# A change to a kernel

A Trainium2 kernel in raw Bass. Each change is traced through the code before it is run; then its result is given, and at the end why.

## The inputs

From the reference program:

~~~python
kernel_name = 'mk_adaln_attn_ffn_d1_seqx_r8_ba4d8b'
~~~

The reference program's inputs, by name, type and shape:

~~~text
x: float32 [8, 128, 512]
itok_B_0_23: int32 [8]
itok_B_4_50: int32 [8]
L0_cond_W: float32 [512, 512]
L0_cond_b: float32 [512]
L0_cond_lora_As: float32 [32, 512, 16]
L0_cond_lora_Bs: float32 [32, 16, 512]
L0_attn_scales_q: float32 [4, 4096]
L0_attn_scales_k: float32 [4, 1024]
L0_attn_scales_v: float32 [4, 1024]
L0_attn_scales_o: float32 [32, 512]
L0_attn_qw_q: int32 [512, 4096]
L0_attn_qw_k: int32 [512, 1024]
L0_attn_qw_v: int32 [512, 1024]
L0_attn_qw_o: int32 [4096, 512]
L0_cond2_A: float32 [64, 512, 16]
L0_cond2_B: float32 [64, 16, 512]
L0_ffn_gamma: float32 [512]
L0_ffn_beta: float32 [512]
L0_ffn_w1: float32 [512, 512]
L0_ffn_b1: float32 [512]
L0_ffn_w3: float32 [512, 512]
L0_ffn_b3: float32 [512]
~~~

## The kernel

This version passes the check below. Parts that the changes do not touch are left out, as marked.

~~~python
import concourse.bass as bass
from concourse import mybir
from contextlib import ExitStack
import numpy as np
F32 = mybir.dt.float32
F32R = mybir.dt.float32r
BF16 = mybir.dt.bfloat16
I32 = mybir.dt.int32
ALU = mybir.AluOpType
ACT = mybir.ActivationFunctionType
AX = mybir.AxisListType
P = 128
B = 8
D = 512
T = B * P
C = D // P
NH, NKV = 32, 8
REP = NH // NKV
R = 16
HALF = T // 2
HB = B // 2
ZERO = 8.0
SCALE = float(1.0 / np.sqrt(np.float32(P)))
MASKED = -3.0e38
MAGIC = 12582912.0
QMAX = 127.0
EPS = 1e-5
TINY = 1e-8
K_ID, K_COS, K_SIN, K_TRI, K_ONE, K_BLK, K_END = 0, P, 2 * P, 3 * P, 4 * P, 5 * P, 5 * P + B
def shape_constants():
    t = np.zeros((P, K_END), np.float32)
    t[:, K_ID:K_ID + P] = np.eye(P, dtype=np.float32)
    inv = (np.float32(1.0) / np.power(np.float32(10000.0), np.arange(0, P, 2, dtype=np.float32) / np.float32(P)))
    ang = (np.arange(P, dtype=np.float32)[None, :] * inv.astype(np.float32)[:, None]).astype(np.float32)
    t[:, K_COS:K_COS + P] = np.concatenate([np.cos(ang), np.cos(ang)], 0)
    t[:, K_SIN:K_SIN + P] = np.concatenate([-np.sin(ang), np.sin(ang)], 0)
    t[:, K_TRI:K_TRI + P] = np.where(np.arange(P)[:, None] >= np.arange(P)[None, :], 0.0, MASKED)
    t[:, K_ONE:K_ONE + P] = 1.0
    t[:, K_BLK:K_BLK + B] = np.arange(P)[:, None] // R == np.arange(B)[None, :]
    return t
def build(nc, x, ids_a, ids_b, W, bias, lora_a, lora_b, sc_q, sc_k, sc_v, sc_o, qw_q, qw_k, qw_v, qw_o,
          low_a, low_b, gamma, beta, w1, b1, w3, b3, out):
    const_dram = nc.inline_tensor(shape_constants(), name="shape_constants").ap()
    ctx = ExitStack()
    with ctx:
        ctx.enter_context(nc.allow_non_contiguous_dma(reason="a bias of 512 values, one per partition"))
        def sb(name, shape, dt=F32):
            return ctx.enter_context(nc.sbuf_tensor(name, shape, dt))
        def sem(name):
            return ctx.enter_context(nc.semaphore(name))
        consts = sb("consts", [P, K_END])
        ident, ones = consts[:, K_ID:K_ID + P], consts[:, K_ONE:K_ONE + P]
        cos, sin = consts[:, K_COS:K_COS + P], consts[:, K_SIN:K_SIN + P]
        low_mask = consts[:, K_BLK:K_BLK + B]
        ident_b = sb("ident_b", [P, P], BF16)
# ... lines 56 to 72 left out
        raw_q = sb("raw_q", [P, 2, HALF])
        raw_kv = sb("raw_kv", [P, 2, HALF])
        swap_q = sb("swap_q", [P, 2, HALF])
        swap_k = sb("swap_k", [P, 2, HALF])
        rope_c = sb("rope_c", [P, 2, HALF])
        rope_s = sb("rope_s", [P, 2, HALF])
        probs = sb("probs", [P, 2, 2, HALF])
        probsT = sb("probsT", [P, 2, HALF])
# ... lines 81 to 95 left out
        WT = sb("WT", [P, C, D])
# ... lines 97 to 99 left out
        x_nat = [o_part[:, b // 3, b % 3, :] for b in range(6)] + [v_flat[:, 0:D], v_flat[:, D:2 * D]]
        W_nat = [raw_q[:, 0, :], raw_q[:, 1, :], raw_kv[:, 0, :], raw_kv[:, 1, :]]
        lA = qT[:, 0, 0:C * P].rearrange("p (c n) -> p c n", c=C)
        lB = qT[:, 0, C * P:C * P + D]
# ... lines 104 to 108 left out
        diag = probsT[:, :, :]
        sc_nat = rope_c[:, 0, :]
        so_nat = rope_c[0:NH, 1, :]
        low_h = kT[:, :]
        q_flat = qT[:, :, :].rearrange("p a (b i) -> p (a b) i", i=D)
        y_ln = [o_part[:, b // 3, b % 3, :] for b in range(6)] + [v_flat[:, 0:D], v_flat[:, D:2 * D]]
        resid = [q_flat[:, b, :] for b in range(4)] + [WT[:, b, :] for b in range(4)]
        y_tmp, y_h, y_g, y_out = raw_q, rope_c, rope_s, probsT
        y_q = w_q
        y_qT = sb("y_qT", [P, 2, 2, C, P], BF16)
# ... lines 119 to 126 left out
        banks = [ctx.enter_context(nc.psum_tensor(f"bank{n}", [P, HALF], F32)) for n in range(8)]
# ... lines 128 to 145 left out
        proj_done, first_group, groups_added = sem("proj_done"), sem("first_group"), sem("groups_added")
        swapped_q, swapped_k = sem("swapped_q"), sem("swapped_k")
        cos_done, sin_done, roped = sem("cos_done"), sem("sin_done"), sem("roped")
        wkv_made, wq_made, wo_made, scales_set = sem("wkv_made"), sem("wq_made"), sem("wo_made"), sem("scales_set")
        vT_done, v_kept = sem("vT_done"), sem("v_kept")
# ... lines 151 to 158 left out
        resT_done, res_kept = sem("resT_done"), sem("res_kept")
        affine_half, affine_done = sem("affine_half"), sem("affine_done")
        yq_made = [sem("y1q_made"), sem("y2q_made")]
        yT_done = [sem("y1T_done"), sem("y2T_done")]
        yT_kept = [sem("y1T_kept"), sem("y2T_kept")]
        ff_done = [sem("ff1_done"), sem("ff2_done")]
        ff_scaled = [sem("ff1_scaled"), sem("ff2_scaled")]
        b1_added, gelu_done = sem("b1_added"), sem("gelu_done")
        res_half, out_made = sem("res_half"), sem("out_made")
        K, V = "k", "v"
        UNITS_0, UNITS_G, ROPES_0, ROPES_G = 8, 12, 6, 10
        def pairs_of_prologue():
            return [(K, 0, 0), (0, 2, 2), (1, 4, 4), (V, 6, None)]
        def pairs_of(g, h, last):
            u, r = UNITS_0 + UNITS_G * g, ROPES_0 + ROPES_G * g
            if last and h >= 2:
                return []
            pairs = {0: [(2, u, r)], 1: [(3, u + 2, r + 2), (K, u + 4, r + 6)],
                     2: [(0, u + 6, r + 4)], 3: [(1, u + 8, r + 8), (V, u + 10, None)]}[h]
            return pairs[:1] if last else pairs
        def over_groups(eng, body):
            body(0, True, False)
            with eng.Fori(1, NKV - 1) as g:
                body(g, False, False)
            body(NKV - 1, False, True)
        def wait(eng, s, n):
            if not isinstance(n, int) or n > 0:
                eng.wait_ge(s, n)
        half = [slice(0, HALF), slice(HALF, T)]
        def raw(kind):
            return raw_kv if kind in (K, V) else raw_q
        def ropes_before(kind, g):
            return ROPES_0 + ROPES_G * g + {2: -2, 3: 0, 0: 2, 1: 4, V: 6}[kind]
        def seq(b):
            return slice(b * P, (b + 1) * P)
        def per_seq(ap):
            return ap.rearrange("p (b n) -> p b n", b=HB)
        def on_each_seq(table):
            return table.unsqueeze(1).broadcast_to([P, HB, P])
        block = ctx.enter_context(nc.Block())
        @block.sync
        def _(sp):
            for b in range(B):
                ia = sp.value_load(ids_a[b:b + 1].unsqueeze(0), min_val=0, max_val=lora_a.shape[0] - 1)
                sp.dma_start(lA[:, :, b * R:(b + 1) * R],
                             lora_a[bass.ds(ia, 1), :, :].rearrange("a (c p) r -> p (a c) r", p=P)).then_inc(d_la, 16)
                sp.dma_start(lB[b * R:(b + 1) * R, :],
                             lora_b[bass.ds(ia, 1), :, :].rearrange("a r o -> (a r) o")).then_inc(d_la, 16)
            def load_kv(g):
                wait(sp, wkv_made, 2 * g)
                for j, w in enumerate((qw_k, qw_v)):
                    sp.dma_start(wkv_i[:, j, :, :], w[:, bass.ds(g * P, P)].rearrange("(c p) n -> p c n", p=P)).then_inc(d_wkv, 16)
            def load_q(g):
                wait(sp, wq_made, REP * g)
                sp.dma_start(wq_i[:, :, :], qw_q[:, bass.ds(g * REP * P, REP * P)].rearrange("(c p) n -> p c n", p=P)).then_inc(d_wq, 16)
            def load_output(g, h):
                m = REP * g + h
                wait(sp, wo_made, m - 1)
                sp.dma_start(wo_i[:, h % 2, :], qw_o[bass.ds(m * P, P), :]).then_inc(d_wo[h % 2], 16)
            load_kv(0)
            load_q(0)
            for b in range(B):
                ib = sp.value_load(ids_b[b:b + 1].unsqueeze(0), min_val=0, max_val=low_a.shape[0] - 1)
                sp.dma_start(nA[:, :, b * R:(b + 1) * R],
                             low_a[bass.ds(ib, 1), :, :].rearrange("a (c p) r -> p (a c) r", p=P)).then_inc(d_na, 16)
                sp.dma_start(nB[b * R:(b + 1) * R, :],
                             low_b[bass.ds(ib, 1), :, :].rearrange("a r i -> (a r) i")).then_inc(d_na, 16)
            for m, row in enumerate((gamma, beta, b1, b3)):
                sp.dma_start(rows[:, m, :], row.partition_broadcast(P)).then_inc(d_rows, 16)
            load_output(0, 0)
            load_output(0, 1)
            def swap(kind, u, before):
                into, done = (swap_k, swapped_k) if kind == K else (swap_q, swapped_q)
                if before is not None:
                    sp.wait_ge(sin_done, before + 2)
                sp.wait_ge(groups_added, 3 * (u + 2))
                for a, b in ((0, P // 2), (P // 2, 0)):
                    sp.dma_start(into[a:a + P // 2, :, :], raw(kind)[b:b + P // 2, :, :]).then_inc(done, 16)
            swap(K, 0, None)
            swap(0, 2, None)
            swap(1, 4, 2)
            load_kv(1)
            load_q(1)
            def body(g, first, last):
                for h in range(REP):
                    pairs = pairs_of(g, h, last)
                    for kind, u, _ in pairs:
                        if kind == K:
                            swap(K, u, 0 if first else ROPES_0 + ROPES_G * (g - 1) + 6)
                        elif kind != V:
                            swap(kind, u, ropes_before(kind, g))
                    if h < 2 or not last:
                        load_output(g + h // 2, (h + 2) % REP)
                    if not last and not isinstance(g, int) or first:
                        if h == 1:
                            load_kv(g + 2)
                        if h == 3:
                            load_q(g + 2)
            body(0, True, False)
            with sp.Fori(1, NKV - 2) as g:
                body(g, False, False)
            body(NKV - 2, False, False)
            body(NKV - 1, False, True)
            for b in range(B):
                sp.wait_ge(out_made, b + 1)
                sp.dma_start(out[b, :, :], y_out[:, b % 2, :]).then_inc(d_out[b % 2], 16)
            for s in d_out:
                sp.wait_ge(s, 16 * (B // 2))
        @block.gpsimd
        def _(pool):
            def set_kv_scales(g):
                for j in range(2):
                    pool.tensor_copy(sc_now[:, REP + j:REP + j + 1, :],
                                     sc_cols[:, bass.ds(NH + NKV * j + g, 1), :]).then_inc(scales_set, 1)
            def set_q_scales(g):
                pool.tensor_copy(sc_now[:, 0:REP, :], sc_cols[:, bass.ds(g * REP, REP), :]).then_inc(scales_set, 1)
            def rope_adds(kind, r, target, free):
                for f in range(2):
                    pool.wait_ge(cos_done, r + f + 1)
                    pool.wait_ge(sin_done, r + f + 1)
                    free(f)
                    pool.tensor_tensor(target[:, half[f]], rope_c[:, f, :], rope_s[:, f, :], ALU.add).then_inc(roped, 1)
            def normalise(n, par, f):
                pool.wait_ge(inv_done, 2 * n + f + 1)
                pr = per_seq(probs[:, par, f, :])
                pool.tensor_tensor(pr, pr, rowinv[:, f, :].unsqueeze(2).broadcast_to([P, HB, P]), ALU.mult).then_inc(probs_done, 1)
            def add_output(n, f):
                unit = 2 * (n - 1) + f
                for c in range(C - 1):
                    pool.wait_ge(o_scaled, 3 * unit + c + 1)
                    wait(pool, o_added, 3 * (unit - 2) + c + 1)
                    a = accT[:, c, half[f]]
                    pool.tensor_tensor(a, a, o_part[:, f, c, :], ALU.add).then_inc(o_added, 1)
            def set_output_scales(n, h):
                wait(pool, o_scaled, 6 * (n - 1))
                wait(pool, o_direct, 2 * (n - 1))
                pool.tensor_copy(so_now[:, h % 2:h % 2 + 1, :], so_cols[:, bass.ds(n, 1), :]).then_inc(so_set, 1)
            pool.wait_ge(scT_kept, 4)
            set_kv_scales(0)
            set_q_scales(0)
            rope_adds(K, 0, kT, lambda f: pool.wait_ge(lin_done, 2 * C))
            rope_adds(0, 2, qT[:, 0, :], lambda f: pool.wait_ge(lin_done, 2 * C))
            rope_adds(1, 4, qT[:, 1, :], lambda f: pool.wait_ge(lowT_done, 2))
            for f in range(2):
                normalise(0, 0, f)
            def body(g, first, last):
                for h in range(REP):
                    n = REP * g + h
                    pairs = pairs_of(g, h, last)
                    ahead = not (last and h == 3)
                    if ahead:
                        normalise(n + 1, (h + 1) % 2, 0)
                    if pairs:
                        kind, u, r = pairs[0]
                        rope_adds(kind, r, qT[:, kind % 2, :], lambda f: pool.wait_ge(scores_done, 2 * n + f + 1))
                    done = UNITS_0 + UNITS_G * g
                    if h == 0 and not last:
                        pool.wait_ge(groups_added, 3 * done)
                        pool.wait_ge(first_group, done)
                        set_kv_scales(g + 1)
                    if h == 1 and not last:
                        pool.wait_ge(groups_added, 3 * (done + 4))
                        pool.wait_ge(first_group, done + 4)
                        set_q_scales(g + 1)
                    if h == 2 and not last:
                        rope_adds(K, r + 2, kT, lambda f: pool.wait_ge(scores_done, 2 * (n + 1) + f + 1))
                    if not (first and h == 0):
                        add_output(n, 0)
                    if ahead:
                        normalise(n + 1, (h + 1) % 2, 1)
                    if not (first and h == 0):
                        add_output(n, 1)
                    set_output_scales(n, h)
            over_groups(pool, body)
            for f in range(2):
                add_output(NH, f)
            pool.wait_ge(d_rows, 64)
            for i in range(B + 4):
                if i < B:
                    pool.wait_ge(ln_done, i + 1)
                    pool.tensor_tensor(y_ln[i], y_ln[i], rows[:, 0, :], ALU.mult).then_inc(affine_half, 1)
                    pool.wait_ge(affine_half, i + 1)
                    pool.tensor_tensor(y_ln[i], y_ln[i], rows[:, 1, :], ALU.add).then_inc(affine_done, 1)
                if 2 <= i < B + 2:
                    b = i - 2
                    pool.wait_ge(ff_scaled[0], b + 1)
                    pool.tensor_tensor(y_h[:, b % 2, :], y_h[:, b % 2, :], rows[:, 2, :], ALU.add).then_inc(b1_added, 1)
                if i >= 4:
                    b = i - 4
                    pool.wait_ge(res_kept, b + 1)
                    if b == 0:
                        pool.wait_ge(ffrow_kept, 2)
                    pool.tensor_tensor(resid[b], resid[b], rows[:, 3, :], ALU.add).then_inc(res_half, 1)
                    pool.wait_ge(res_half, b + 1)
                    pool.wait_ge(ff_scaled[1], b + 1)
                    if b >= 2:
                        pool.wait_ge(d_out[b % 2], 16 * (b // 2))
                    pool.tensor_tensor(y_out[:, b % 2, :], probs[:, 0, b % 2, :], resid[b], ALU.add).then_inc(out_made, 1)
        @block.scalar
        def _(act):
# ... lines 359 to 371 left out
            def load_ff(k):
                m, c = ff_w[k]
                act.dma_start(w_nat[:, k % 2, :], (w1, w3)[m][seq(c), :]).then_inc(d_ff[k % 2], 16)
# ... lines 375 to 383 left out
            for k in range(2 * C):
                c, f = k // 2, k % 2
                act.wait_ge(lin_done, k + 1)
                act.activation(h_hi[:, c, half[f]], banks[k % 4][:, :], ACT.Identity, bias=bias_col[:, c:c + 1]).then_inc(hi_made, 1)
                m, oc = ff_w[k]
                act.wait_ge(ffT_done, k + 1)
# ... lines 390 to 401 left out
            def dequant(dst, src, made):
                act.activation(dst, src, ACT.Copy, bias=-ZERO).then_inc(made, 1)
            def dequant_kv(g, j):
                act.wait_ge(d_wkv, 32 * g + 32)
                dequant(wkv[:, j, :, :], wkv_i[:, j, :, :], wkv_made)
            def dequant_q(g, slot):
                act.wait_ge(d_wq, 16 * g + 16)
                dequant(wq[:, slot, :, :], wq_i[:, :, slot * P:(slot + 1) * P], wq_made)
            def scale_of(kind):
                return {K: REP, V: REP + 1}.get(kind, kind)
            def first(kind, u, f, free):
                free(f)
                act.wait_ge(proj_done, 4 * (u + f) + 1)
                act.activation(raw(kind)[:, f, :], proj_bank[0][:, :], ACT.Copy,
                               scale=sc_now[:, scale_of(kind), 0:1]).then_inc(first_group, 1)
            def after_rope(r):
                def free(f):
                    act.wait_ge(cos_done, r + f + 1)
                    act.wait_ge(sin_done, r + f + 1)
                return free
            def after_v(turned):
                return lambda f: act.wait_ge(vT_done, turned + f + 1)
            def exps(n, par, f):
                act.wait_ge(negmax_done, 2 * n + f + 1)
                for b in range(HB):
                    e = act.activation(probs[:, par, f, seq(b)], score_bank[f][:, seq(b)], ACT.Exp,
                                       bias=negmax[:, f, b:b + 1], scale=SCALE, accum_out=rowsum[:, par, f, b:b + 1])
                e.then_inc(exp_done, 1)
            def keep_values(turned):
                for f in range(2):
                    act.wait_ge(vT_done, turned + f + 1)
                    act.activation(v_now[:, HB * f:HB * f + HB, :], per_seq(flow_bank[f][:, :]), ACT.Copy).then_inc(v_kept, 1)
            def keep_context(n, h, f):
                act.wait_ge(pv_done, 2 * n + f + 1)
                wait(act, o_done, 8 * (n - 2) + 4 * f + 4)
                act.activation(ctx_hi[:, h % 2, half[f]], flow_bank[f][:, :], ACT.Copy).then_inc(ctx_kept, 1)
            def scale_output(n, h, f):
                unit = 2 * (n - 1) + f
                act.wait_ge(so_set, n)
                for c in range(C - 1):
                    act.wait_ge(o_done, 4 * unit + c + 1)
                    wait(act, o_added, 3 * (unit - 2) + c + 1)
                    act.activation(o_part[:, f, c, :], proj_bank[c][:, :], ACT.Copy,
                                   scale=so_now[:, (h - 1) % 2, c:c + 1]).then_inc(o_scaled, 1)
            dequant_kv(0, 0)
            dequant_q(0, 0)
            dequant_kv(0, 1)
            for slot in range(1, REP):
                dequant_q(0, slot)
            act.wait_ge(scales_set, 3)
            nothing = lambda f: None
            for (kind, u, r), free in zip(pairs_of_prologue(), (nothing, nothing, after_rope(2), after_rope(0))):
                for f in range(2):
                    first(kind, u, f, free)
            for f in range(2):
                exps(0, 0, f)
            def body(g, first_body, last):
                for h in range(REP):
                    n = REP * g + h
                    pairs = pairs_of(g, h, last)
                    def project(pair, f):
                        kind, u, r = pair
                        if kind == K:
                            act.wait_ge(scales_set, 3 * (g + 1) + 2)
                        if kind == 0:
                            act.wait_ge(scales_set, 3 * (g + 2))
                        first(kind, u, f, after_v(2 * g) if kind == K else after_rope(ropes_before(kind, g)))
                    after_first = not (first_body and h == 0)
                    ahead = not (last and h == 3)
                    def keep_turned(f):
                        act.wait_ge(probsT_done, 2 * n + f + 1)
                        act.activation(probsT[:, f, :], flow_bank[f][:, :], ACT.Copy).then_inc(probsT_kept, 1)
                    if pairs:
                        project(pairs[0], 0)
                    act.wait_ge(d_wo[h % 2], 16 * (2 * g + h // 2 + 1))
                    wait(act, o_done, 8 * (n - 1))
                    dequant(wo[:, h % 2, :], wo_i[:, h % 2, :], wo_made)
                    if not last:
                        used = 4 * (UNITS_0 + UNITS_G * g)
                        if h == 0:
                            act.wait_ge(proj_done, used)
                            dequant_kv(g + 1, 0)
                            dequant_q(g + 1, 0)
                        if h == 1:
                            dequant_kv(g + 1, 1)
                            dequant_q(g + 1, 1)
                        if h == 2:
                            act.wait_ge(proj_done, used + 8)
                            dequant_q(g + 1, 2)
                        if h == 3:
                            act.wait_ge(proj_done, used + 16)
                            dequant_q(g + 1, 3)
                    if h == 0:
                        keep_values(2 * g)
                    keep_turned(0)
                    if pairs:
                        project(pairs[0], 1)
                    if ahead:
                        exps(n + 1, (h + 1) % 2, 0)
                    if after_first:
                        scale_output(n, h, 0)
                    keep_turned(1)
                    if after_first:
                        scale_output(n, h, 1)
                    for pair in pairs[1:]:
                        project(pair, 0)
                    if ahead:
                        exps(n + 1, (h + 1) % 2, 1)
                    keep_context(n, h, 0)
                    for pair in pairs[1:]:
                        project(pair, 1)
                    keep_context(n, h, 1)
            over_groups(act, body)
# ... lines 515 to 521 left out
            def keep_yT(m, b):
                act.wait_ge(yT_done[m], b + 1)
                act.activation(y_qT[:, m, b % 2, :, :],
                               banks[4 * m + b % 2][:, 0:C * P // 2].bitcast(BF16).rearrange("p (c n) -> p c n", c=C),
                               ACT.Copy).then_inc(yT_kept[m], 1)
# ... lines 527 to 538 left out
        def _(dve):
            own = [0]
            def link(ins):
                own[0] += 1
                ins.then_inc(dve_own, 1)
                dve.wait_ge(dve_own, own[0])
            dve.wait_ge(d_const, 16)
            dve.tensor_scalar(lora_mask[:, :], low_mask, 2.0, None, ALU.mult).then_inc(mask_made, 1)
            dve.tensor_copy(ident_b[:, :], ident).then_inc(consts_made, 1)
            dve.tensor_copy(tri_b[:, :], consts[:, K_TRI:K_TRI + P]).then_inc(consts_made, 1)
            dve.wait_ge(mask_made, 1)
            def quantise(src, top, scale, inv, tmp, dst, made):
                link(dve.tensor_reduce(top, src, AX.X, ALU.max, apply_absolute_value=True))
                link(dve.tensor_scalar(scale, top, 1.0 / QMAX, TINY, ALU.mult, ALU.max))
                link(dve.reciprocal(inv, scale))
                link(dve.tensor_scalar(tmp, src, inv, MAGIC, ALU.mult, ALU.add))
                link(dve.tensor_scalar(tmp, tmp, MAGIC + QMAX, MAGIC - QMAX, ALU.min, ALU.max))
                dve.tensor_scalar(dst, tmp, MAGIC, None, ALU.subtract).then_inc(made, 1)
            def quantise_weights(k):
                m, c = k // C, k % C
                dve.wait_ge(d_ff[k % 2], 16 * (k // 2) + 16)
                if k >= 2:
                    dve.wait_ge(ffT_done, k - 1)
                s = ff_scale[:, m, c:c + 1]
                quantise(w_nat[:, k % 2, :], ff_inv[:, m, c:c + 1], s, ff_inv[:, m, c:c + 1], w_tmp[:, k % 2, :],
                         w_q[:, k % 2, :], ffq_made)
                dve.tensor_scalar(diag[:, m, seq(c)], ident, s, None, ALU.mult).then_inc(diag_made, 1)
            for b in range(1, B, 2):
                dve.wait_ge(xT_done, b + 1)
# ... lines 568 to 579 left out
            for f in range(2):
                dve.wait_ge(u_done, f + 1)
                dve.tensor_tensor(per_seq(uT[:, half[f]]), per_seq(banks[5 + f][:, :]),
                                  lora_mask[:, HB * f:HB * f + HB].unsqueeze(2).broadcast_to([P, HB, P]),
                                  ALU.mult).then_inc(u_kept, 1)
            quantise_weights(0)
            for k in range(2 * C):
# ... lines 587 to 589 left out
                dve.wait_ge(hi_made, k + 1)
                dve.scalar_tensor_tensor(out=h_lo[:, c, half[f]], in0=banks[k % 4][:, :], scalar=bias_col[:, c:c + 1],
                                         in1=h_hi[:, c, half[f]], op0=ALU.add, op1=ALU.subtract).then_inc(lo_made, 1)
            def scale_of(kind):
                return {K: REP, V: REP + 1}.get(kind, kind)
            def add_groups(kind, u, f):
                into = raw(kind)[:, f, :]
                dve.wait_ge(first_group, u + f + 1)
                for j in range(1, C):
                    dve.wait_ge(proj_done, 4 * (u + f) + j + 1)
                    if j > 1:
                        dve.wait_ge(groups_added, 3 * (u + f) + j - 1)
                    dve.scalar_tensor_tensor(out=into, in0=proj_bank[j][:, :],
                                             scalar=sc_now[:, scale_of(kind), j:j + 1], in1=into,
                                             op0=ALU.mult, op1=ALU.add).then_inc(groups_added, 1)
            def rope_cos(kind, u, r, f):
                dve.wait_ge(groups_added, 3 * (u + f) + 3)
                wait(dve, roped, r + f - 1)
                dve.tensor_tensor(per_seq(rope_c[:, f, :]), per_seq(raw(kind)[:, f, :]), on_each_seq(cos), ALU.mult).then_inc(cos_done, 1)
            def rope_sin(kind, r, f, pair):
                swap, swapped = (swap_k, swapped_k) if kind == K else (swap_q, swapped_q)
                dve.wait_ge(swapped, 32 * pair + 32)
                wait(dve, roped, r + f - 1)
                dve.tensor_tensor(per_seq(rope_s[:, f, :]), per_seq(swap[:, f, :]), on_each_seq(sin), ALU.mult).then_inc(sin_done, 1)
            def rope(kind, u, r, pair):
                for f in range(2):
                    rope_cos(kind, u, r, f)
                for f in range(2):
                    rope_sin(kind, r, f, pair)
            def maxima(n, f):
                dve.wait_ge(scores_done, 2 * n + f + 1)
                dve.tensor_reduce(rowmax[:, f, :], per_seq(score_bank[f][:, :]), AX.X, ALU.max).then_inc(max_found, 1)
                dve.wait_ge(max_found, 2 * n + f + 1)
                dve.tensor_scalar(negmax[:, f, :], rowmax[:, f, :], -SCALE, None, ALU.mult).then_inc(negmax_done, 1)
            def inverse(n, par, f):
                dve.wait_ge(exp_done, 2 * n + f + 1)
                wait(dve, probs_done, 2 * (n - 1) + f + 1)
                dve.reciprocal(rowinv[:, f, :], rowsum[:, par, f, :]).then_inc(inv_done, 1)
            def split_context(n, h, f):
                dve.wait_ge(ctx_kept, 2 * n + f + 1)
                dve.tensor_tensor(ctx_lo[:, h % 2, half[f]], flow_bank[f][:, :], ctx_hi[:, h % 2, half[f]],
                                  ALU.subtract).then_inc(ctx_split, 1)
            def add_output(n, h, f):
                unit, c = 2 * (n - 1) + f, C - 1
                dve.wait_ge(so_set, n)
                dve.wait_ge(o_done, 4 * unit + C)
                wait(dve, o_direct, unit - 1)
                a = accT[:, c, half[f]]
                dve.scalar_tensor_tensor(out=a, in0=proj_bank[c][:, :], scalar=so_now[:, (h - 1) % 2, c:c + 1],
                                         in1=a, op0=ALU.mult, op1=ALU.add).then_inc(o_direct, 1)
            dve.wait_ge(scales_set, 3)
            for kind, u, r in pairs_of_prologue():
                for f in range(2):
                    add_groups(kind, u, f)
                if kind != V:
                    rope(kind, u, r, kind if kind != K else 0)
            for f in range(2):
                maxima(0, f)
            for f in range(2):
                inverse(0, 0, f)
            def body(g, first_body, last):
                for h in range(REP):
                    n = REP * g + h
                    pairs = pairs_of(g, h, last)
                    def add_first(f):
                        if pairs:
                            kind, u, r = pairs[0]
                            if kind == 0:
                                dve.wait_ge(scales_set, 3 * (g + 2))
                            add_groups(kind, u, f)
                    def add_second(f):
                        for kind, u, _ in pairs[1:]:
                            if kind == K:
                                dve.wait_ge(scales_set, 3 * (g + 1) + 2)
                            add_groups(kind, u, f)
                    def maxima_ahead(f):
                        if not (last and h == 3):
                            maxima(n + 1, f)
                    def inverse_ahead(f):
                        if not (last and h == 3):
                            inverse(n + 1, (h + 1) % 2, f)
                    def cos_part(f):
                        if pairs:
                            rope_cos(*pairs[0], f)
                    def sin_part(f):
                        if pairs:
                            rope_sin(pairs[0][0], pairs[0][2], f, n + 2)
                    def output_part(f):
                        if not (first_body and h == 0):
                            add_output(n, h, f)
                    add_first(0)
                    maxima_ahead(0)
                    add_first(1)
                    maxima_ahead(1)
                    cos_part(0)
                    inverse_ahead(0)
                    output_part(0)
                    cos_part(1)
                    sin_part(0)
                    output_part(1)
                    sin_part(1)
                    if h == 2 and not last:
                        u, r = UNITS_0 + UNITS_G * g + 4, ROPES_0 + ROPES_G * g + 6
                        rope(K, u, r, g + 1)
                    add_second(0)
                    inverse_ahead(1)
                    add_second(1)
                    for f in range(2):
                        split_context(n, h, f)
# ... lines 699 to 702 left out
            for f in range(2):
                dve.wait_ge(lowh_done, f + 1)
                dve.tensor_tensor(per_seq(low_h[:, half[f]]), per_seq(flow_bank[f][:, :]),
                                  low_mask[:, HB * f:HB * f + HB].unsqueeze(2).broadcast_to([P, HB, P]),
                                  ALU.mult).then_inc(lowh_kept, 1)
            for b in range(B):
                dve.wait_ge(low_done, b + 1)
# ... lines 710 to 712 left out
            for b in range(B):
                ins = dve.bn_aggr(moments[:, b, :], stats[:, b, :])
                if b == B - 1:
                    link(ins)
            link(dve.tensor_scalar(var[:, :], moments[:, :, 1], EPS, None, ALU.add))
            dve.tensor_scalar(rstd[:, 2, :], var[:, :], 0.5, None, ALU.mult).then_inc(var_done, 1)
            dve.wait_ge(std_done, 1)
            link(dve.reciprocal(rstd[:, 0, :], std[:, :]))
            link(dve.tensor_tensor(rstd[:, 1, :], rstd[:, 0, :], rstd[:, 0, :], ALU.mult))
            link(dve.tensor_tensor(rstd[:, 1, :], rstd[:, 1, :], rstd[:, 2, :], ALU.mult))
            link(dve.tensor_scalar(rstd[:, 1, :], rstd[:, 1, :], -1.0, 1.5, ALU.mult, ALU.add))
            link(dve.tensor_tensor(rstd[:, 0, :], rstd[:, 0, :], rstd[:, 1, :], ALU.mult))
            for b in range(B):
                dve.tensor_scalar(y_ln[b], banks[b][:, :], moments[:, b, 0:1], rstd[:, 0, b:b + 1],
                                  ALU.subtract, ALU.mult).then_inc(ln_done, 1)
            def quantise_rows(m, b, src):
                if b >= 2 or m == 1:
                    pass
                quantise(src, y_max[:, m, b:b + 1], y_scale[:, m, b:b + 1], y_inv[:, m, b:b + 1], y_tmp[:, m, :],
                         y_q[:, m, :], yq_made[m])
            for i in range(B + 4):
# ... lines 734 to 739 left out
                if 2 <= i < B + 2:
# ... lines 741 to 744 left out
                    dve.scalar_tensor_tensor(out=y_h[:, b % 2, :], in0=banks[2 + b % 2][:, :], scalar=y_scale[:, 0, b:b + 1],
                                             in1=ff_row[:, 0, :], op0=ALU.mult, op1=ALU.mult).then_inc(ff_scaled[0], 1)
                if 3 <= i < B + 3:
                    b = i - 3
# ... lines 749 to 752 left out
                if i >= 4:
# ... lines 754 to 757 left out
                    dve.scalar_tensor_tensor(out=probs[:, 0, b % 2, :], in0=banks[6 + b % 2][:, :], scalar=y_scale[:, 1, b:b + 1],
                                             in1=ff_row[:, 1, :], op0=ALU.mult, op1=ALU.mult).then_inc(ff_scaled[1], 1)
        @block.tensor
        def _(pe):
# ... lines 762 to 788 left out
            for f in range(2):
                for c in range(C):
                    mm = pe.matmul(banks[5 + f][:, :], lA[:, c, :], accT[:, c, half[f]], start=(c == 0), stop=(c == C - 1))
                mm.then_inc(u_done, 1)
            def turn_weights(k):
                pe.wait_ge(ffq_made, k + 1)
                if k == 0:
                    pe.wait_ge(scT_kept, 4)
                if k == 1:
                    pe.wait_ge(u_kept, 2)
                if k >= 2:
                    pe.wait_ge(ffT_kept, k - 1)
                for c in range(C):
                    mm = pe.transpose(banks[4 + k % 2][:, c * P // 2:(c + 1) * P // 2].bitcast(BF16), w_q[:, k % 2, seq(c)], ident_b[:, :])
                mm.then_inc(ffT_done, 1)
            pe.wait_ge(WT_act, 2)
            pe.wait_ge(WT_dve, 2)
            for k in range(2 * C):
# ... lines 807 to 811 left out
                pe.wait_ge(u_kept, f + 1)
                pe.matmul(banks[k % 4][:, :], lB[:, seq(o)], uT[:, half[f]], start=False, stop=True).then_inc(lin_done, 1)
                turn_weights(k)
            for m in range(2):
# ... lines 816 to 828 left out
            def wait_bank(j, m):
                if j < C - 1:
                    wait(pe, o_scaled, 3 * m + j + 1)
                else:
                    wait(pe, o_direct, m + 1)
            def project(kind, u, f, after=None):
                if f == 0:
                    weights(kind)
                for j in range(C):
                    if after is not None:
                        wait_bank(j, after)
                    if j == 0:
                        wait(pe, first_group, u + f)
                    else:
                        wait(pe, groups_added, 3 * (u + f - 1) + j)
                    w = {K: wkv[:, 0, j, :], V: wkv[:, 1, j, :]}.get(kind)
                    if w is None:
                        w = wq[:, kind, j, :]
                    pe.matmul(proj_bank[j][:, :], w, h_hi[:, j, half[f]], start=True, stop=False)
                    pe.matmul(proj_bank[j][:, :], w, h_lo[:, j, half[f]], start=False, stop=True).then_inc(proj_done, 1)
            def scores(n, par, f):
                wait(pe, exp_done, 2 * (n - 1) + f + 1)
                pe.matmul(score_bank[f][:, :], ident_b[:, :], on_each_seq(tri_b[:, :]), start=True, stop=False)
                for b in range(HB):
                    t = seq(HB * f + b)
                    mm = pe.matmul(score_bank[f][:, seq(b)], qT[:, par, t], kT[:, t], start=False, stop=(b == HB - 1))
                mm.then_inc(scores_done, 1)
            def turn_values(turned, u):
                for f in range(2):
                    pe.wait_ge(groups_added, 3 * (u + f) + 3)
                    for b in range(HB):
                        mm = pe.transpose(flow_bank[f][:, seq(b)], raw_kv[:, f, seq(b)], ident)
                    mm.then_inc(vT_done, 1)
            def output(n, h, f, after=None):
                unit = 2 * (n - 1) + f
                pe.wait_ge(ctx_split, unit + 1)
                pe.wait_ge(wo_made, n)
                for c in range(C):
# ... lines 867 to 873 left out
                    pe.matmul(proj_bank[c][:, :], w, ctx_hi[:, (h - 1) % 2, half[f]], start=True, stop=False)
                    pe.matmul(proj_bank[c][:, :], w, ctx_lo[:, (h - 1) % 2, half[f]], start=False, stop=True).then_inc(o_done, 1)
            made = {}
            def weights(kind):
                s, count = made[kind]
                pe.wait_ge(s, count)
            made.update({K: (wkv_made, 1), V: (wkv_made, 2), 0: (wq_made, 1), 1: (wq_made, 2)})
            for kind, u, r in pairs_of_prologue():
                for f in range(2):
                    project(kind, u, f)
            pe.wait_ge(roped, 4)
            for f in range(2):
                scores(0, 0, f)
            def body(g, first_body, last):
                for h in range(REP):
                    n = REP * g + h
                    pairs = pairs_of(g, h, last)
                    after_first = not (first_body and h == 0)
                    nxt = REP * (g + 1)
                    made.update({2: (wq_made, REP * g + 3), 3: (wq_made, REP * g + 4), K: (wkv_made, 2 * (g + 1) + 1),
                                 V: (wkv_made, 2 * (g + 1) + 2), 0: (wq_made, nxt + 1), 1: (wq_made, nxt + 2)})
                    def project_first(f):
                        if pairs:
                            project(*pairs[0][:2], f, after=2 * (n - 2) + 1)
                    def project_second(f):
                        for pair in pairs[1:]:
                            project(*pair[:2], f, after=2 * (n - 1) + 1)
                    def scores_ahead(f):
                        if last and h == 3:
                            return
                        at = ROPES_0 + ROPES_G * g
                        pe.wait_ge(roped, {0: at, 1: at + 2, 2: at + 4, 3: at + 8}[h])
                        scores(n + 1, (h + 1) % 2, f)
                    def turn_probs(f):
                        wait(pe, ctx_split, 2 * (n - 1) + f + 1)
                        pe.wait_ge(probs_done, 2 * n + f + 1)
                        if h == 0:
                            pe.wait_ge(v_kept, 2 * g + f + 1)
                        for b in range(HB):
                            mm = pe.transpose(flow_bank[f][:, seq(b)], probs[:, h % 2, f, seq(b)], ident)
                        mm.then_inc(probsT_done, 1)
                    def context(f):
                        pe.wait_ge(probsT_kept, 2 * n + f + 1)
                        for b in range(HB):
                            mm = pe.matmul(flow_bank[f][:, seq(b)], v_now[:, HB * f + b, :], probsT[:, f, seq(b)],
                                           start=(b == 0), stop=(b == HB - 1), skip_group_check=True)
                        mm.then_inc(pv_done, 1)
                    project_first(0)
                    scores_ahead(0)
                    if h == 0:
                        for f in range(2):
                            wait(pe, ctx_split, 2 * (n - 1) + f + 1)
                        turn_values(2 * g, UNITS_0 + UNITS_G * g - 2)
                    turn_probs(0)
                    project_first(1)
                    scores_ahead(1)
                    if after_first:
                        output(n, h, 0, after=pairs[0][1] + 1 if pairs else None)
                    turn_probs(1)
                    if after_first:
                        output(n, h, 1)
                    project_second(0)
                    context(0)
                    project_second(1)
                    context(1)
# ... lines 939 to 976 left out
_INS = ['x', 'itok_B_0_23', 'itok_B_4_50', 'L0_cond_W', 'L0_cond_b', 'L0_cond_lora_As', 'L0_cond_lora_Bs',
# ... lines 978 to 980 left out
def kernel(**inputs):
# ... lines 982 to 985 left out
    for name in _INS:
        a = np.ascontiguousarray(inputs[name])
        arrays[f"in_{name}"] = a
        args.append(nc.dram_tensor(f"in_{name}", a.shape, mybir.dt.from_np(a.dtype), kind="ExternalInput").ap())
    out = nc.dram_tensor("out", (B, P, D), F32, kind="ExternalOutput").ap()
# ... lines 991 to 994 left out
~~~

## The check

Each version is built for the chip and then run in the instruction-level simulator with its race detector on. The run must end, and the outputs must be finite and agree with the reference within bounds. A version can fail by a data race, a semaphore race, a deadlock, NaN or inf, wrong values, a read of memory that it has not written, or a refusal by the build. The simulator fills memory that was never written with NaN and refuses most reads of bytes that still belong to an earlier tile. The race detector takes semaphore waits and drains, with what follows from them, as order. Queue order serves between TensorE's matmuls and transposes, except in the row-tile case below; on another engine it does not order a compute instruction's write after an earlier compute instruction's read, whatever the distance. It also counts as data races, when nothing orders them, two engines on one PSUM bank and 32-partition quadrant, reads included; two matmuls from different row tiles of one tiling mode into one bank and quadrant; and two Pool instructions in which different Q7 cores both read or both write the same 16 partitions, the cores being counted from each operand's start partition. A wait on an engine's compute instruction covers its earlier compute instructions. Most reads of SBUF or PSUM bytes last written under another tensor's name are refused, padding included.

## Change 1, to the kernel above

~~~diff
--- before.py
+++ after.py
@@ -187,6 +187,8 @@
         half = [slice(0, HALF), slice(HALF, T)]
         def raw(kind):
             return raw_kv if kind in (K, V) else raw_q
+        def rope_places(kind):
+            return (raw_kv, swap_k) if kind == K else (rope_c, rope_s)
         def ropes_before(kind, g):
             return ROPES_0 + ROPES_G * g + {2: -2, 3: 0, 0: 2, 1: 4, V: 6}[kind]
         def seq(b):
@@ -230,13 +232,13 @@
             def swap(kind, u, before):
                 into, done = (swap_k, swapped_k) if kind == K else (swap_q, swapped_q)
                 if before is not None:
-                    sp.wait_ge(sin_done, before + 2)
+                    sp.wait_ge(*before)
                 sp.wait_ge(groups_added, 3 * (u + 2))
                 for a, b in ((0, P // 2), (P // 2, 0)):
                     sp.dma_start(into[a:a + P // 2, :, :], raw(kind)[b:b + P // 2, :, :]).then_inc(done, 16)
             swap(K, 0, None)
             swap(0, 2, None)
-            swap(1, 4, 2)
+            swap(1, 4, (sin_done, 4))
             load_kv(1)
             load_q(1)
             def body(g, first, last):
@@ -244,9 +246,9 @@
                     pairs = pairs_of(g, h, last)
                     for kind, u, _ in pairs:
                         if kind == K:
-                            swap(K, u, 0 if first else ROPES_0 + ROPES_G * (g - 1) + 6)
+                            swap(K, u, (roped, 2 if first else ROPES_0 + ROPES_G * (g - 1) + 8))
                         elif kind != V:
-                            swap(kind, u, ropes_before(kind, g))
+                            swap(kind, u, (sin_done, ropes_before(kind, g) + 2))
                     if h < 2 or not last:
                         load_output(g + h // 2, (h + 2) % REP)
                     if not last and not isinstance(g, int) or first:
@@ -273,11 +275,12 @@
             def set_q_scales(g):
                 pool.tensor_copy(sc_now[:, 0:REP, :], sc_cols[:, bass.ds(g * REP, REP), :]).then_inc(scales_set, 1)
             def rope_adds(kind, r, target, free):
+                cos_part, sin_part = rope_places(kind)
                 for f in range(2):
                     pool.wait_ge(cos_done, r + f + 1)
                     pool.wait_ge(sin_done, r + f + 1)
                     free(f)
-                    pool.tensor_tensor(target[:, half[f]], rope_c[:, f, :], rope_s[:, f, :], ALU.add).then_inc(roped, 1)
+                    pool.tensor_tensor(target[:, half[f]], cos_part[:, f, :], sin_part[:, f, :], ALU.add).then_inc(roped, 1)
             def normalise(n, par, f):
                 pool.wait_ge(inv_done, 2 * n + f + 1)
                 pr = per_seq(probs[:, par, f, :])
@@ -311,6 +314,7 @@
                     if pairs:
                         kind, u, r = pairs[0]
                         rope_adds(kind, r, qT[:, kind % 2, :], lambda f: pool.wait_ge(scores_done, 2 * n + f + 1))
+                    set_output_scales(n, h)
                     done = UNITS_0 + UNITS_G * g
                     if h == 0 and not last:
                         pool.wait_ge(groups_added, 3 * done)
@@ -328,7 +332,6 @@
                         normalise(n + 1, (h + 1) % 2, 1)
                     if not (first and h == 0):
                         add_output(n, 1)
-                    set_output_scales(n, h)
             over_groups(pool, body)
             for f in range(2):
                 add_output(NH, f)
@@ -419,6 +422,8 @@
                     act.wait_ge(cos_done, r + f + 1)
                     act.wait_ge(sin_done, r + f + 1)
                 return free
+            def after_k(r):
+                return lambda f: act.wait_ge(roped, r + f + 1)
             def after_v(turned):
                 return lambda f: act.wait_ge(vT_done, turned + f + 1)
             def exps(n, par, f):
@@ -450,7 +455,7 @@
                 dequant_q(0, slot)
             act.wait_ge(scales_set, 3)
             nothing = lambda f: None
-            for (kind, u, r), free in zip(pairs_of_prologue(), (nothing, nothing, after_rope(2), after_rope(0))):
+            for (kind, u, r), free in zip(pairs_of_prologue(), (nothing, nothing, after_rope(2), after_k(0))):
                 for f in range(2):
                     first(kind, u, f, free)
             for f in range(2):
@@ -465,7 +470,8 @@
                             act.wait_ge(scales_set, 3 * (g + 1) + 2)
                         if kind == 0:
                             act.wait_ge(scales_set, 3 * (g + 2))
-                        first(kind, u, f, after_v(2 * g) if kind == K else after_rope(ropes_before(kind, g)))
+                        first(kind, u, f, after_v(2 * g) if kind == K else
+                              after_k(ropes_before(kind, g)) if kind == V else after_rope(ropes_before(kind, g)))
                     after_first = not (first_body and h == 0)
                     ahead = not (last and h == 3)
                     def keep_turned(f):
@@ -602,18 +608,22 @@
                     dve.scalar_tensor_tensor(out=into, in0=proj_bank[j][:, :],
                                              scalar=sc_now[:, scale_of(kind), j:j + 1], in1=into,
                                              op0=ALU.mult, op1=ALU.add).then_inc(groups_added, 1)
-            def rope_cos(kind, u, r, f):
+            def rope_cos(kind, u, r, f, pair):
                 dve.wait_ge(groups_added, 3 * (u + f) + 3)
-                wait(dve, roped, r + f - 1)
-                dve.tensor_tensor(per_seq(rope_c[:, f, :]), per_seq(raw(kind)[:, f, :]), on_each_seq(cos), ALU.mult).then_inc(cos_done, 1)
+                if kind == K:
+                    dve.wait_ge(swapped_k, 32 * pair + 32)
+                else:
+                    wait(dve, roped, r + f - 1)
+                dve.tensor_tensor(per_seq(rope_places(kind)[0][:, f, :]), per_seq(raw(kind)[:, f, :]), on_each_seq(cos), ALU.mult).then_inc(cos_done, 1)
             def rope_sin(kind, r, f, pair):
                 swap, swapped = (swap_k, swapped_k) if kind == K else (swap_q, swapped_q)
                 dve.wait_ge(swapped, 32 * pair + 32)
-                wait(dve, roped, r + f - 1)
-                dve.tensor_tensor(per_seq(rope_s[:, f, :]), per_seq(swap[:, f, :]), on_each_seq(sin), ALU.mult).then_inc(sin_done, 1)
+                if kind != K:
+                    wait(dve, roped, r + f - 1)
+                dve.tensor_tensor(per_seq(rope_places(kind)[1][:, f, :]), per_seq(swap[:, f, :]), on_each_seq(sin), ALU.mult).then_inc(sin_done, 1)
             def rope(kind, u, r, pair):
                 for f in range(2):
-                    rope_cos(kind, u, r, f)
+                    rope_cos(kind, u, r, f, pair)
                 for f in range(2):
                     rope_sin(kind, r, f, pair)
             def maxima(n, f):
@@ -638,11 +648,13 @@
                 dve.scalar_tensor_tensor(out=a, in0=proj_bank[c][:, :], scalar=so_now[:, (h - 1) % 2, c:c + 1],
                                          in1=a, op0=ALU.mult, op1=ALU.add).then_inc(o_direct, 1)
             dve.wait_ge(scales_set, 3)
+            turned = None
             for kind, u, r in pairs_of_prologue():
                 for f in range(2):
                     add_groups(kind, u, f)
-                if kind != V:
-                    rope(kind, u, r, kind if kind != K else 0)
+                if turned:
+                    rope(*turned)
+                turned = (kind, u, r, 0 if kind == K else kind)
             for f in range(2):
                 maxima(0, f)
             for f in range(2):
@@ -670,7 +682,7 @@
                             inverse(n + 1, (h + 1) % 2, f)
                     def cos_part(f):
                         if pairs:
-                            rope_cos(*pairs[0], f)
+                            rope_cos(*pairs[0], f, n + 2)
                     def sin_part(f):
                         if pairs:
                             rope_sin(pairs[0][0], pairs[0][2], f, n + 2)
~~~

### Trace

1. The diff in order:
 - `rope_places(kind)`: K uses `(raw_kv, swap_k)`, the others `(rope_c, rope_s)`.
 - SP `swap` takes a (semaphore, count) pair. The prologue swap of head 1 waits `sin_done` 4. The body's K swap waits `roped`, the q swaps `sin_done`.
 - Pool `rope_adds` reads the two parts from `rope_places`.
 - Pool `set_output_scales(n, h)` moves up, before both `add_output` calls; it writes `so_now` and increments `so_set`.
 - ACT gains `after_k(r)`, waiting `roped` r+f+1. It is used by V in the prologue and in the body.
 - DVE `rope_cos` gains `pair`; for K it waits `swapped_k` and both products are in place. K loses the `roped` waits.
 - The DVE prologue loop ropes one pair late, through `turned`.
 - `cos_part` passes `n + 2`.

2. `rope_places`: for K, Pool reads SBUF `raw_kv` and `swap_k` and writes `kT`, with shapes [P, HALF] per half. Pool may read SBUF. Both tensors are written under their own names: `raw_kv` by ACT `first` and by `add_groups`, `swap_k` by the two SP DMAs, which cover partitions 0-63 and 64-127. Legal and written.

3. Does the in-place cosine destroy bytes that the swap DMA still reads? K, f=0: `dve.wait_ge(swapped_k, 32 * pair + 32)` with pair 0 waits 32, which is both DMAs at 16. The DMA page of the Trainium skill says that the data has landed only at the full count, and here 32 is the total. Each DMA moves both halves, so half 1 is covered too. The product also follows `groups_added` 3 for f=0 and 6 for f=1. Closed for the prologue.

4. Body, g=1: K in group g has u = 8+12+4 = 24, pair g+1 = 2, so the wait is 96. The swaps so far are the prologue's, g=0's and g=1's: three times 32 = 96. These counts agree. The in-place products of the K before it must be read before `swap_k` is overwritten. SP waits `roped` 6+10*0+8 = 14, and the K of g=0 has r = 12, so its two adds are 13 and 14. For g=0 the wait is 2, the prologue K adds. Closed by `(roped, ...)`.

5. May V overwrite `raw_kv` before Pool has read the cosine product? The prologue has `after_k(0)`: `roped` 1 and 2 are the K adds. In the body, `ropes_before(V, 0)` = 6+6 = 12, giving 13 and 14, K again. At g=7 the last body has no V, since `h >= 2` returns none. The next K write to `raw_kv` is held by `after_v(2g)`. Closed.

6. Moved `set_output_scales`: for n=2 it waits `o_scaled` 6 and `o_direct` 2. ACT reaches `o_scaled` 6 in its iteration n=1, units 0 and 1. That scaling needs `so_set` 1, incremented in Pool's n=0, and for these units the `o_added` wait is 3*(0-2)+c+1 or 3*(1-2)+c+1, at most 0 for c up to 2, so it is skipped. For n=3, `o_scaled` 12 includes unit 3, which needs `o_added` 3*1+c+1 = up to 6, from Pool's n=1 and n=2... the increments up to 6 come from units 0 and 1, added in Pool's n=1, which is past. The slot h%2 was last used by unit pair n-2, which is what the waits cover. No cycle arises from the move.

7. The prologue loop on DVE. By hand:
 - trip K (u=0): `add_groups` for f=0, 1; `turned` is None, so no rope; `turned` becomes (K, 0, 0, 0).
 - trip 0 (u=2): `add_groups`, needing `first_group` 3 and 4; then `rope(K, 0, 0, 0)`, after which `cos_done` = 2 and `sin_done` = 2; `turned` becomes (0, 2, 2, 0).
 - trip 1 (u=4): `add_groups(1, 4, 0)` first, and it begins with `dve.wait_ge(first_group, u + f + 1)`, that is 5. Only after this comes `rope(0, 2, 2, 0)`.
 - trip V (u=6): `add_groups`, then `rope(1, 4, 4, 1)`.
 The rope arguments and swap pairs are right. The question is who supplies `first_group` 5 while head 0 is still unroped.

8. ACT runs `zip(pairs_of_prologue(), (nothing, nothing, after_rope(2), after_k(0)))`. Its calls are `first(K, 0, ...)` twice and `first(0, 2, ...)` twice, giving `first_group` = 4. The third pair is (1, 4, 4) with `after_rope(2)`. In `first`, `free(f)` comes before the activation, so for f=0 ACT executes `act.wait_ge(cos_done, r + f + 1)` = 3 and `sin_done` 3. That guard belongs to `raw_q`, which heads 0 and 1 share.

9. Can `cos_done` reach 3? Its printed increment is in `rope_cos`. K gives 1 and 2; the third is `rope_cos(0, 2, 2, 0, 0)`, reached in DVE trip 1 after both `add_groups(1, 4, f)`. DVE stands at `first_group` 5, with the count at 4. ACT stands at `cos_done` 3, with the count at 2. Each waits on the other. In the old loop `rope(0, ...)` ran in trip 0, before DVE asked for unit 4, so the count was met. The edit kept `after_rope(2)` while moving the rope behind the wait.

10. Could another engine free it? Pool finishes `rope_adds(K, 0, ...)` and stops at `cos_done` 3 for head 0. SP's `swap(1, 4, (sin_done, 4))` waits for 4. PE project of head 1 half 0 can fill bank 0, but half 1 needs `first_group` 5. None of the printed lines there increments `first_group` or `cos_done`.

11. Does a race come earlier? Before the stop, the new accesses are the K products and Pool's K adds. The adds wait `cos_done` and `sin_done` f+1, which cover the DVE writes. `rope_sin` for K waits `swapped_k` 32 again, and nothing else reads `swap_k` then. Nothing unordered was found there.

12. Weighing: the in-place K buffers are closed by `roped` and `swapped_k`. The DVE/ACT cycle in the prologue is independent of timing and of input values, since both sides are fixed program order with fixed counts. The forecast is a hang before the first scores.

Verdict before the run: it deadlocks (chance of passing: 2 in 100).

### Result

The version deadlocked.

~~~text
DeadlockException: Deadlock detected!
simulate(): machine quiescent with 21 timeline(s) still parked — deadlock:
  Core 0: DVE waits for ACT, ACT waits for DVE.
  The program has branches, so an instruction said to be still to come may never run.
  Core 0: DVE is stuck at I-2813 (EventSemaphore, just before kernel.py:608): first_group (Sem143) is 4 and must be >= 5. ACT I-1517 (Activation, kernel.py:418) would add 1, but comes 1 instruction after I-1516, where ACT is stuck; 31 more instructions would add to it.
  Core 0: ACT is stuck at I-1516 (EventSemaphore, just before kernel.py:4
~~~

## Trying a fix

Steps 7 to 9 found this cycle. The message's DVE line, `first_group` 4 against 5, is the head-1 request of step 7; ACT, one instruction before the supplier, matches step 8's guard. Head 0 must be roped before `add_groups(1, 4, 0)`; the other late ropes can stay.

~~~diff
--- before.py
+++ after.py
@@ -651,7 +651,9 @@
             turned = None
             for kind, u, r in pairs_of_prologue():
+                if kind == 1:
+                    rope(*turned)
                 for f in range(2):
                     add_groups(kind, u, f)
-                if turned:
+                if turned and kind != 1:
                     rope(*turned)
                 turned = (kind, u, r, 0 if kind == K else kind)
~~~

DVE now ropes head 0 with `first_group` at 4, so `cos_done` and `sin_done` reach 4 and ACT may refill `raw_q`. Its `swapped_q` 32 and `roped` 1 and 2 need only earlier work. K is roped before V asks for unit 6, so `after_k(0)` is met. Rope order and counts stay K, 0, 1. The main risk is a hidden fault in the body or a left-out alias of `swap_k`; the printed counts there agree. Chance of passing: 88 in 100.

The patched version passed the check.

The pass confirms that roping head 0 before DVE asks for head 1 frees the prologue, and that nothing behind it fails in the simulator; the patched version was not run on a chip. It cures the fault. Head 0 gives up its delay behind the next pair's group sums, while K and head 1 keep theirs. Giving head 1 a raw buffer of its own, with that guard dropped, is another place, if space allows.

## Why change 1 failed

The rule comes from the code: two engine programs in fixed order, each waiting for an increment that the other issues only after its own wait, never end. Before the change, `rope` ran in the same trip as its `add_groups`, so head 0 released `raw_q` before DVE asked for the next head that shares it. A chip would hang as well; not run.

The trace in hindsight. The forecast was right, by the real cause. Steps 7 to 9 decided it.

Step 6 says that `o_added` up to 6 comes "from Pool's n=1 and n=2". Units 0 and 1, three increments each, are both added in Pool's n=1 alone; the same sentence then corrects itself.

The failing run stops in the prologue, so it settles none of the body checks. The patched version keeps the in-place K rope, the moved `set_output_scales` and the order K, 0, 1, V of the pairs. Its pass supports steps 3 to 6 in the simulator only.

To carry over. When a loop is changed to run one stage a trip late, list each wait of the other engines that needs that stage's increment, and check that the work now placed before it does not need those engines to have passed that wait. Buffers shared by consecutive trips, like `raw_q` for heads 0 and 1, are one place where such a cycle can close.
